# A change to a kernel

A Trainium2 kernel in raw Bass. Each change is traced through the code before it is run; then its result is given, and at the end why.

## The inputs

The reference program's inputs, by name, type and shape:

~~~text
L0_attn_x: float32 [1, 2048, 128]
L0_attn_W_in: float32 [2564, 128]
L0_attn_dw_weight: float32 [256, 4]
L0_attn_dw_bias: float32 [256]
L0_attn_W_out: float32 [128, 256]
L0_attn_skip: float32 [256]
L0_attn_dt_bias: float32 [4]
L0_attn_theta_raw: float32 [4, 128]
L0_attn_k_raw: float32 [4, 128]
L0_ffn_router_w: float32 [128, 8]
L0_ffn_router_b: float32 [8]
L0_ffn_sw1: float32 [128, 256]
L0_ffn_sb1: float32 [256]
L0_ffn_sw2: float32 [256, 128]
L0_ffn_sb2: float32 [128]
L0_ffn_rw1: float32 [8, 128, 256]
L0_ffn_rb1: float32 [8, 256]
L0_ffn_rw2: float32 [8, 256, 128]
L0_ffn_rb2: float32 [8, 128]
~~~

## The kernel

This version passes the check below. Parts that the changes do not touch are left out, as marked.

~~~python
from contextlib import ExitStack
import concourse.bass as bass
from concourse import mybir
F32 = mybir.dt.float32
ALU = mybir.AluOpType
ACT = mybir.ActivationFunctionType
AX = mybir.AxisListType
T, DM = 2048, 128
NH, HD, NS = 4, 64, 128
DI = NH * HD
TAPS = 4
NE, NX, HF = 8, 9, 256
TS = 128
GT = 4
NT, NG = T // TS, T // (TS * GT)
KP = GT * NH
GC = GT * TS
SL = TS + 1
MID = TS // 2
PC = KP * SL
DT_MIN, DT_MAX = 1e-4, 0.1
E_MAX = 0.11
PI = 3.141592653589793
K_MAX = 0.5
EPS_LN, EPS_L2 = 1e-5, 1e-8
HALO = TAPS - 1
COL_Z, COL_U, COL_DT, COL_BC = 0, DI, 2 * DI, 2 * DI + NH
DS = MID // 2
SKIP_SLOT, EXPERT_SLOT, EXPERT_SLOTS, FILL_SLOT = 8, 9, 6, 43
MAT_OPS = 14
ROUTER_STAGES = 8
STEP_OPS = 2 * DS
UNITS = tuple((g, 0, GT) for g in range(NG - 1)) + ((NG - 1, 0, GT // 2), (NG - 1, GT // 2, GT))
EARLY, LAST = NG - 1, NG
ST = 4 * KP * 2
RING, CHUNK = 16, 8
CHUNKS = DS // CHUNK
CONV_AFTER = ((0, 3), (1, 6), (2, 8), (3, 8))
FILLS = ((0, 16), (16, 8), (24, 8))
FILL_OPS = 8 * len(FILLS)
PRODUCTS, COPIES, SUMS, NORMS, NORMS_C, TAIL, TAIL_T, OUT = 1, 2, 0, 2, 4, 4, 6, 7
MASK, UBAR, GATES, TILE_OUT, STATE_SUM, STATE = 2, 3, 5, 6, 7, 3
MID_STEPS = KP + OUT + 1
A_STATS, A_XN, A_XNT = KP - 2, KP - 1, KP
STEPS_OF = (MID_STEPS,) * (NG - 1) + (KP + 1,)
END = NT - 1
TURNED = NH * END
L_U, L_Z = KP + 4, KP + 6
P_FIRST = (KP + 1, KP + 2)
F_INV, F_BETA, F_DEN, F_ALPHA = KP + 2, KP + 3, KP + 3, KP + 5
(F_STATS, F_XN, F_XNT, F_LOGITS, F_EXP, F_LOG1P, F_ROWS, F_BCAST, F_LOG, F_SCAN, F_CENTRE) = (
    0, 2, 3, 5, 6, 7, 8, 9, 13, 15, 17)
F_LOG_HEADS = F_BCAST + 2
def due(g, k, lag):
    c, r = divmod(k - lag - (NH - 1), NH)
    return [GT * g + c] if r == 0 and 0 <= c < GT else []
def view(t, offset, *dims):
    full = t[:]
    return bass.AP(tensor=full.tensor, offset=full.offset + offset,
                   ap=[list(full.ap[0])] + [[s, n] for s, n in dims])
def build(nc, x, w_inT, dw_wT, dw_bT, w_outT, skipT_in, dt_bias, theta_rawT, k_rawT,
          router_w, router_b, sw1, sb1T, sw2, sb2, rw1, rb1T, rw2, rb2, out):
    ctx = ExitStack()
    with ctx:
        def sb(name, *shape, dtype=F32):
            return ctx.enter_context(nc.sbuf_tensor(name, list(shape), dtype))
        def sem(name):
            return ctx.enter_context(nc.semaphore(name))
# ... lines 69 to 85 left out
        before = sb("before", 128, NE, NE)
# ... lines 87 to 100 left out
        ab = sb("ab", NS, 2 * PC)
        DTN = 1
        szT = sb("szT", 128, 2, GC)
        uT = sb("uT", 128, 2, GC)
        us = sb("us", 128, GT, DI)
        pr = sb("pr", NS, 4 * PC)
        hist = sb("hist", NS, RING * ST)
        start = sb("start", NS, ST)
        tp = sb("tp", NS, 2 * ST)
        tf = [sb(f"tf{i}", 128, GT * NE * NE) for i in range(2)]
        dtr = tf[1][0:KP, 0:TS]
        lraw, lx, le, lp0, lp1 = (tf[0][:, i * KP:(i + 1) * KP] for i in range(5))
        lp = [lp0, lp1]
        sqs = sb("sqs", NS, 2 * 4 * TS)
        squares = lambda t, i: t[:, i * 4 * TS:(i + 1) * 4 * TS].rearrange("p (j t) -> p j t", j=4)
        sq = [squares(sqs, 0), squares(sqs, 1), squares(hist, 0), squares(hist, 1), squares(hist, 2)]
        NSQ = len(sq)
        mm = [sb(f"mm{i}", NS, 4, 2, TS) for i in range(2)]
        big = sb("big", 128, 16 * 2 * TS)
        part = lambda i: big[:, i * 2 * TS:(i + 1) * 2 * TS].rearrange("p (i t) -> p i t", i=2)
# ... lines 121 to 156 left out
        def bank(name):
            return ctx.enter_context(nc.psum_tensor(name, [128, 512], F32))
        BC = [bank("BC0"), bank("BC1")]
        GV = [bank("GV0"), bank("GV1")]
        G_COLS, V_COLS = slice(0, TS), slice(TS, 3 * TS)
        RR = bank("RR")
        OO = bank("OO")
        YY = [RR, OO]
        HB = [bank("HB0"), bank("HB1")]
        ld_x = [sem(f"ld_x{g}") for g in range(NG)]
        ld_s, ld_u, ld_w, ld_f, st_out = sem("ld_s"), sem("ld_u"), sem("ld_w"), sem("ld_f"), sem("st_out")
        cst, cst_g, prep, prep_a = sem("cst"), sem("cst_g"), sem("prep"), sem("prep_a")
        taps_done = sem("taps_done")
        ln_var, ln_rstd, ln_xn = sem("ln_var"), sem("ln_rstd"), sem("ln_xn")
        h_ready, h_free = sem("h_ready"), sem("h_free")
        dt_e, dt_exp, dt_done = sem("dt_e"), sem("dt_exp"), sem("dt_done")
        den_done, ln_den, lcum, de_done, ab_done = (sem(s) for s in
                                                    ("den_done", "ln_den", "lcum", "de_done", "ab_done"))
        skip_done = sem("skip_done")
        inv_done = sem("inv_done")
        tr_done, x_done = sem("tr_done"), sem("x_done")
        inv_den, beta_done = sem("inv_den"), sem("beta_done")
        mat_f, mat_p, mat_d, mat_e, step, conv, fill = (sem(s) for s in
            ("mat_f", "mat_p", "mat_d", "mat_e", "step", "conv", "fill"))
        bc_ready, sq_done, vc_done, mul_done, wv_done = (sem(s) for s in
            ("bc_ready", "sq_done", "vc_done", "mul_done", "wv_done"))
        gv_done, gm_done, vt_done, ub_done, gate_done = (sem(s) for s in
            ("gv_done", "gm_done", "vt_done", "ub_done", "gate_done"))
        r_done, tail_done, rts_done, rt_done, z_done, y1_done, op_done, x2_done, xi_done = (sem(s) for s in
            ("r_done", "tail_done", "rts_done", "rt_done", "z_done", "y1_done", "op_done", "x2_done",
# ... lines 187 to 190 left out
        def coef2(f, kind, second):
            slot = MID + 1 + second if f else MID - second
            return view(ab, kind * PC + slot, (SL, KP), (2 if f else -2, DS))
        c1 = lambda f, second: coef2(f, 1 - f, second)
        c2 = lambda f, second: coef2(f, f, second)
        def entry(f, row, operand):
            comp = lambda role: f if role == "x" else 1 - f
            return view(big, ((2 * f + comp(operand)) * 2 + comp(row)) * DS * KP, (DS, KP), (1, DS))
        scr = lambda f, i: view(mm[f], i * DS * KP, (DS, KP), (1, DS))
        scr_x = lambda f: view(hist, f * DS * KP, (DS, KP), (1, DS))
        def fill_part(fill_op, scratch, i0, n, part):
            row = lambda f, comp, out: view(pr, comp * 2 * PC + (MID + 2 * i0 + out if f else MID - 2 * i0 - out),
                                            (SL, 2 * KP), (2 if f else -2, n))
            coef = lambda f, kind: view(ab, kind * PC + (MID + 1 + 2 * i0 if f else MID - 2 * i0),
                                        (SL, KP), (0, 2), (2 if f else -2, n))
            tmp = lambda f: view(scratch[f], 0, (n, 2 * KP), (1, n))
            what, f = divmod(part, 2)
            if what == 0:
                fill_op(tmp(f), coef(f, 1 - f), row(f, 1 - f, 0), ALU.mult)
            if what == 1:
                fill_op(row(f, f, 1), row(f, f, 0), tmp(f), ALU.subtract)
            if what == 2:
                fill_op(tmp(f), coef(f, f), row(f, f, 1), ALU.mult)
            if what == 3:
                fill_op(row(f, 1 - f, 1), row(f, 1 - f, 0), tmp(f), ALU.add)
        HC = GT * MID
# ... lines 217 to 223 left out
        def ln_index(kind, g):
            if kind == LN1:
                return max(2 * g - 1, 0)
            return 2 * g + 2 if g < NG - 1 else NG + g
# ... lines 228 to 231 left out
        USE = {}
        def plan(*name):
            USE[name] = len(USE)
        def plan_early(g, k):
            if k == F_XNT:
                plan("xnT", g)
            if k == F_LOGITS:
                plan("logits", g)
            if k == F_ROWS:
                plan("rows", g)
            if 0 <= k - F_BCAST < NH:
                plan("bcast", g, k - F_BCAST)
# ... lines 244 to 296 left out
            def dma_x(g):
                if g >= 3:
                    sp.wait_ge(st_out, 16 * (g - 2))
                sp.dma_start(xr[g % 3][:], xv[g]).then_inc(ld_x[g], 16)
# ... lines 301 to 330 left out
        LD_S, LD_U, LD_W, LD_F = 3 * 16, 2 * 16, 4 * 16, 11 * 16
        @block.tensor
        def _(pe):
            uses = [0]
            def h_bank(*name):
                n = USE[name]
                assert n == uses[0]
                uses[0] += 1
                if n >= 2:
                    pe.wait_ge(h_free, n - 1)
                return HB[n % 2]
            def norm_T(kind, g):
                pe.wait_ge(ln_xn, ln_index(kind, g) + 1)
                hb = h_bank("xnT" if kind == LN1 else "xnT2", g)
                for c in range(*(UNITS[g][1:] if kind == LN2 else (0, GT))):
                    last = pe.transpose(hb[:, c * TS:(c + 1) * TS], xn[:, c, :], ident[:])
                last.then_inc(h_ready, 1)
# ... lines 348 to 371 left out
            def u_part(g, i, j, hb):
                o = i * 2 * TS
                for k in range(TAPS):
                    last = pe.matmul(hb[:, j * 2 * TS:(j + 1) * 2 * TS], taps[:, k, j * 128:(j + 1) * 128],
                                     xnTs[g % 2][:, o + k:o + k + 2 * TS], start=(k == 0), stop=(k == TAPS - 1))
                return last
# ... lines 378 to 398 left out
            def router(u):
                pe.wait_ge(h_free, h_read_of("xnT2", u))
                hb = h_bank("router", u)
                for c in range(*UNITS[u][1:]):
                    last = pe.matmul(hb[:, NE * c:NE * c + NE], xnT2[:, c * TS:(c + 1) * TS], rw[:],
                                     start=True, stop=True)
                last.then_inc(h_ready, 1)
            def router_T(u):
                pe.wait_ge(w9_done, u + 1)
                hb = h_bank("w9T", u)
                for c in range(*UNITS[u][1:]):
                    last = pe.transpose(hb[0:NX, c * TS:(c + 1) * TS], w9[:, c, :], ident[:])
                last.then_inc(h_ready, 1)
# ... lines 412 to 426 left out
            def expert_out(u, e):
                pe.wait_ge(h_free, h_read_of("hidden", u, e, 1) if whole(u) else h_read_of("hidden", u, e))
                g, c0, c1 = UNITS[u]
                n = u * NX + e
                h = hh_of(u, n)
                if e >= 2:
                    pe.wait_ge(acc, acc_before(u, e - 1))
                elif u == EARLY:
                    pe.wait_ge(gm_done, NT * NH)
                    pe.wait_ge(vt_done, TURNED)
                yb = banks_of(u)[n % 2]
                for c in range(c0, c1):
                    to = slice((c - c0) * TS, (c - c0 + 1) * TS)
                    for i in range(2):
                        last = pe.matmul(yb[:, to], h[:, i, to], w2[:, e, i, :],
                                         start=(i == 0), stop=(i == 1 and e != NE))
                    if e == NE:
                        last = pe.matmul(yb[:, to], w9T[:, c * TS:(c + 1) * TS], b2[:], start=False, stop=True)
                last.then_inc(y_ready, 1)
            def proj(q):
                g, k = divmod(q, KP)
                c, h = divmod(k, NH)
                if q >= 2:
                    pe.wait_ge(mul_done, q - 1)
                b = BC[q % 2]
                xt = xnTs[g % 2][:, HALO + c * TS:HALO + (c + 1) * TS]
                for j in range(4):
                    col = COL_BC + h * 4 * NS + (0, 2, 1, 3)[j] * NS
                    last = pe.matmul(b[:, j * TS:(j + 1) * TS], winT[:, col:col + NS], xt, start=True, stop=True)
                last.then_inc(bc_ready, 1)
            def sums(tile):
                q = NH * tile
                hb = h_bank("sums", tile)
                pe.wait_ge(sq_done, q + NH)
                for i in range(2):
                    for h in range(NH):
                        last = pe.matmul(hb[32 * h:32 * h + 1, 0:2 * TS], ones[:],
                                         sq[(q + h) % NSQ][:, 2 * i:2 * i + 2, :], start=(i == 0), stop=(i == 1))
                last.then_inc(h_ready, 1)
# ... lines 466 to 477 left out
            def norms_back(tile):
                pe.wait_ge(h_free, h_read_of("sums", tile))
                hb = h_bank("norms", tile)
                for i in range(2):
                    last = pe.transpose(hb[:, i * TS:(i + 1) * TS], rrow[:, i, :], ident[:])
                last.then_inc(h_ready, 1)
            def norms_C(tile):
                pe.wait_ge(inv_done, tile + 1)
                hb = h_bank("normsC", tile)
                for h in range(NH):
                    last = pe.matmul(hb[h % 2 * HD:(h % 2 + 1) * HD, h // 2 * TS:(h // 2 + 1) * TS],
                                     rinv[:, 1, h:h + 1].broadcast_to([128, HD]), ident[:], start=True, stop=True)
                last.then_inc(h_ready, 1)
# ... lines 491 to 519 left out
            def tail_T(tile):
                pe.wait_ge(rts_done, tile + 1)
                for i in range(2):
                    for j in range(2):
                        last = pe.transpose(RR[:, i * DI + j * 128:i * DI + (j + 1) * 128], rts[:, j, i, :], ident[:])
                last.then_inc(rt_done, 1)
            def op(tile):
                g, c = divmod(tile, GT)
                pe.wait_ge(skip_done, g + 1)
                pe.wait_ge(y1_done, tile + 1)
                for i in range(2):
                    pe.matmul(OO[:, 2 * TS:2 * TS + DM], uT[:, i, c * TS:(c + 1) * TS], woT[:, i, :],
                              start=(i == 0), stop=False)
                for i in range(2):
                    last = pe.matmul(OO[:, 2 * TS:2 * TS + DM], y1[tile % 2][:, i, :], woT[:, i, :],
                                     start=False, stop=(i == 1))
                last.then_inc(op_done, 1)
# ... lines 537 to 547 left out
            for g in range(NG):
                for k in range(STEPS_OF[g]):
                    for tile in due(g, k, OUT):
                        op(tile)
                    if 2 <= k + 1 < KP:
                        proj(KP * g + k + 1)
                    if g + 1 < NG and k in P_FIRST:
                        proj(KP * (g + 1) + P_FIRST.index(k))
                    for tile in due(g, k, NORMS):
                        norms_back(tile)
                    for tile in due(g, k, NORMS_C):
                        norms_C(tile)
                    for tile in due(g, k, TAIL):
                        tail(tile)
# ... lines 562 to 586 left out
                        if e == NE:
                            router_T(g)
                        hidden(g, e)
                        if e:
                            expert_out(g, e - 1)
                    expert_out(g, NE)
            norms_back(END)
            tail_T(END - 1)
            router(EARLY)
            op(END - 1)
            norms_C(END)
            hidden(EARLY, 0)
            tail(END)
# ... lines 600 to 620 left out
        def _(act):
            uses = [0]
            def h_read(*name):
                n = USE[name]
                assert n == uses[0]
                uses[0] += 1
                act.wait_ge(h_ready, n + 1)
                return HB[n % 2]
            by_tile = lambda t: t.rearrange("p (c t) -> p c t", c=GT)
            def front_early(g, k):
# ... lines 631 to 648 left out
                if 0 <= k - F_BCAST < NH:
                    h = k - F_BCAST
                    hb = h_read("bcast", g, h)
                    if h == 0 and g:
                        act.wait_ge(de_done, NH + g - 1)
                        act.wait_ge(fill, FILL_OPS * g)
                    act.activation(den_of(h), hb[:].rearrange("p (c f t) -> p c f t", c=GT, f=2), ACT.Identity,
                                   bias=kvec[:, h:h + 1], scale=avec[:, h:h + 1])
                    act.activation(view(ab, DTN + h * SL, (NH * SL, GT), (1, TS)), by_tile(hb[:]), ACT.Copy)\
                        .then_inc(h_free, 1)
                if g == 0 and 0 <= k - F_LOG_HEADS < NH:
                    h = k - F_LOG_HEADS
                    act.wait_ge(den_done, h + 1)
# ... lines 662 to 665 left out
            def head_powers():
                for h in range(NH):
                    act.wait_ge(lcum, h + 1)
                    act.activation(powers_of(PC, h), logs_of(h), ACT.Exp, scale=-1.0).then_inc(inv_den, 1)
                    act.activation(powers_of(0, h), logs_of(h), ACT.Exp).then_inc(de_done, 1)
            def inverse_den(g):
                act.wait_ge(lcum, NH + 2 * g)
                act.wait_ge(wv_done, KP * g)
                for f in range(2):
                    last = act.activation(powers_at(PC, f), logs_at(f), ACT.Exp, scale=-1.0)
                last.then_inc(inv_den, 1)
            def running_den(g):
                for f in range(2):
                    last = act.activation(powers_at(0, f), logs_at(f), ACT.Exp)
                last.then_inc(de_done, 1)
# ... lines 681 to 694 left out
                if what == "us":
                    if g:
                        act.wait_ge(ub_done, before)
                    last = act.activation(us[:, 2 * i:2 * i + 2, :], hb[:].rearrange("p (c d) -> p c d", c=2), ACT.Copy)
                last.then_inc(h_free, 1)
            def convert(g, n):
                act.wait_ge(step, STEP_OPS * g + 2 * CHUNK * (n + 1))
                if g and n == 0:
                    act.wait_ge(mul_done, KP * g)
                    act.wait_ge(tr_done, g)
                for f in range(2):
                    slot = MID + (2 * CHUNK * n + 2 if f else -2 * CHUNK * n - 2)
                    last = act.activation(view(pr, slot, (SL, 4 * KP), (2 if f else -2, CHUNK)),
                                          view(hist, n * CHUNK % RING * ST + f * 4 * KP, (1, 4 * KP), (ST, CHUNK)),
                                          ACT.Copy)
                last.then_inc(conv, 1)
            def pair(q):
                act.wait_ge(bc_ready, q + 1)
                if q and q % KP == 0:
                    act.wait_ge(y_ready, NX * (q // KP))
                b = BC[q % 2]
                if q >= NSQ:
                    act.wait_ge(h_ready, h_read_of("sums", (q - NSQ) // NH))
                if q % KP == 0:
                    act.wait_ge(conv, CHUNKS * (q // KP + 1))
                act.activation(sq[q % NSQ], b[:].rearrange("p (j t) -> p j t", j=4), ACT.Square).then_inc(sq_done, 1)
            def vt_copy(q):
                act.wait_ge(gv_done, q + 1)
                if q >= 8:
                    act.wait_ge(tail_done, (q - 8) // NH + 1)
                act.activation(vts[q % 8][:], GV[q % 2][:, V_COLS].rearrange("p (i n) -> p i n", i=2), ACT.Copy)\
                    .then_inc(vt_done, 1)
            def sums_copy(tile):
                hb = h_read("sums", tile)
                if tile:
                    act.wait_ge(h_free, h_read_of("norms", tile - 1))
                act.activation(rrow[:], hb[:, 0:2 * TS].rearrange("p (j t) -> p j t", j=2), ACT.Copy)\
                    .then_inc(h_free, 1)
            def norms_copy(tile):
                hb = h_read("norms", tile)
                if tile:
                    act.wait_ge(inv_done, tile)
                act.activation(nsq[:], view(hb, 0, (TS, 2), (32, NH)), ACT.Identity, bias=eps_l2[:]).then_inc(h_free, 1)
            def norms_C_copy(tile):
                hb = h_read("normsC", tile)
                if tile:
                    act.wait_ge(gate_done, tile)
                act.activation(rcb[:], hb[:, 0:2 * TS].rearrange("p (i t) -> p i t", i=2), ACT.Copy)\
                    .then_inc(h_free, 1)
            def rts_copy(tile):
                act.wait_ge(r_done, tile + 1)
                if tile:
                    act.wait_ge(rt_done, tile)
                act.activation(rts[:], RR[:].rearrange("p (j i n) -> p j i n", j=2, i=2), ACT.Copy)\
                    .then_inc(rts_done, 1)
            def norm2(u):
                hb = h_read("xnT2", u)
                g, c0, c1 = UNITS[u]
                if 0 < u < LAST:
                    act.wait_ge(y_ready, NX * u)
                act.activation(xnT2[:, c0 * TS:c1 * TS], hb[:, c0 * TS:c1 * TS], ACT.Copy).then_inc(h_free, 1)
            def router_read(u):
                hb = h_read("router", u)
                g, c0, c1 = UNITS[u]
                act.activation(lg[:, c0:c1], hb[:, c0 * NE:c1 * NE].rearrange("p (c e) -> p c e", e=NE), ACT.Copy)\
                    .then_inc(h_free, 1)
            def router_exp(u):
                g, c0, c1 = UNITS[u]
                act.wait_ge(lg_c, u + 1)
                act.activation(el[:, c0:c1], ls[:, c0:c1], ACT.Exp).then_inc(el_done, 1)
            def router_T(u):
                hb = h_read("w9T", u)
                cols = slice(UNITS[u][1] * TS, UNITS[u][2] * TS)
                act.activation(w9T[:, cols], hb[0:NX, cols], ACT.Copy).then_inc(h_free, 1)
# ... lines 769 to 859 left out
        def _(dve):
            chain = [0]
            def link(ins):
                chain[0] += 1
                ins.then_inc(dve_chain, 1)
                dve.wait_ge(dve_chain, chain[0])
            def norm_stats(kind, u):
# ... lines 867 to 875 left out
                link(last)
                dve.tensor_scalar(mv[:, c0:c1, 1], mv[:, c0:c1, 1], EPS_LN, None, ALU.add).then_inc(ln_var, 1)
            def norm_apply(kind, u):
                g, c0, c1 = UNITS[u] if kind == LN2 else (u, 0, GT)
# ... lines 880 to 922 left out
            def denominators(g, h):
                dve.wait_ge(h_free, h_read_of("bcast", g, h))
                dve.tensor_tensor(den_of(h), den_of(h), view(ab, DTN + h * SL, (NH * SL, GT), (MID, 2), (1, MID)),
                                  ALU.mult).then_inc(den_done, 1)
            def head_sums(h):
                dve.wait_ge(ln_den, h + 1)
                for f in range(2):
                    run = view(lden, NH * HC + h * HC if f else (h + 1) * HC - 1, (1 if f else -1, HC))
                    last = dve.tensor_tensor_scan(run, keep[:, 0:HC], run, 0.0, ALU.mult, ALU.add if f else ALU.subtract)
                last.then_inc(lcum, 1)
# ... lines 933 to 944 left out
            def beta(g):
                dve.wait_ge(inv_den, NH + g)
                dve.tensor_tensor(view(ab, PC + 1, (SL, KP), (1, TS)), view(de, PC + 1, (SL, KP), (1, TS)),
                                  view(ab, DTN, (SL, KP), (1, TS)), ALU.mult).then_inc(beta_done, 1)
            def alpha(g):
                dve.wait_ge(beta_done, NH + g)
                dve.wait_ge(de_done, NH + g)
                for h in range(NH):
                    last = dve.scalar_tensor_tensor(out=view(ab, h * SL + 1, (NH * SL, GT), (1, TS)),
                                                    in0=view(de, h * SL, (NH * SL, GT), (1, TS)),
                                                    scalar=avec[:, h:h + 1],
                                                    in1=view(ab, DTN + h * SL, (NH * SL, GT), (1, TS)),
                                                    op0=ALU.mult, op1=ALU.mult)
                last.then_inc(ab_done, 1)
            W0 = 2 * PC
            issued = [0]
            def step_op(*args):
                if issued[0]:
                    dve.wait_ge(step, issued[0])
                dve.tensor_tensor(*args).then_inc(step, 1)
                issued[0] += 1
            def identity_states():
                for op in range(2):
                    for col in range(2):
                        one = 1.0 if op == col else 0.0
                        dve.memset(view(start, 2 * KP * op + col, (4 * KP, 2), (2, KP)), one)
                        last = dve.memset(view(pr, W0 * op + SL * col + MID, (2 * SL, KP), (1, 1)), one)
                return last
            def first_matrices():
                def after(n):
                    dve.wait_ge(mat_f, n)
                dve.wait_ge(ab_done, 1)
                for f in range(2):
                    dve.tensor_tensor(scr(f, 0), c1(f, 0), c2(f, 0), ALU.mult).then_inc(mat_f, 1)
                for f in range(2):
                    dve.tensor_tensor(scr_x(f), c1(f, 1), c2(f, 0), ALU.mult).then_inc(mat_f, 1)
                for f in range(2):
                    after(1 + f)
                    dve.tensor_scalar(scr(f, 1), scr(f, 0), -1.0, 1.0, ALU.mult, ALU.add).then_inc(mat_f, 1)
                for f in range(2):
                    after(3 + f)
                    dve.tensor_scalar(entry(f, "x", "x"), scr_x(f), -1.0, 1.0, ALU.mult, ALU.add).then_inc(mat_f, 1)
                for f in range(2):
                    after(5 + f)
                    dve.tensor_tensor(scr(f, 0), c1(f, 1), scr(f, 1), ALU.mult).then_inc(mat_f, 1)
                for f in range(2):
                    after(7 + f)
                    dve.tensor_tensor(scr_x(f), c2(f, 1), entry(f, "x", "x"), ALU.mult).then_inc(mat_f, 1)
                for f in range(2):
                    after(9 + f)
                    dve.scalar_tensor_tensor(out=entry(f, "x", "v"), in0=scr(f, 0), scalar=-1.0, in1=c1(f, 0),
                                             op0=ALU.mult, op1=ALU.subtract).then_inc(mat_f, 1)
                for f in range(2):
                    after(11 + f)
                    dve.tensor_tensor(entry(f, "v", "x"), c2(f, 0), scr_x(f), ALU.add).then_inc(mat_f, 1)
                for f in range(2):
                    after(13 + f)
                    dve.tensor_tensor(scr(f, 0), c2(f, 1), entry(f, "x", "v"), ALU.mult).then_inc(mat_f, 1)
                for f in range(2):
                    after(17 + f)
                    dve.tensor_tensor(entry(f, "v", "v"), scr(f, 1), scr(f, 0), ALU.add).then_inc(mat_f, 1)
                after(20)
            def matrices(g, part):
                def after(n):
                    dve.wait_ge(mat_d, MAT_OPS * (g - 1) + n)
                if part == 0:
                    dve.wait_ge(ab_done, g + 1)
                    dve.wait_ge(wv_done, KP * g)
                    dve.wait_ge(h_ready, h_read_of("sums", GT * g - 1))
                    for f in range(2):
                        dve.tensor_tensor(scr(f, 0), c1(f, 0), c2(f, 0), ALU.mult).then_inc(mat_d, 1)
                    dve.tensor_tensor(scr_x(1), c1(1, 1), c2(1, 0), ALU.mult).then_inc(mat_d, 1)
                if part == 1:
                    for f in range(2):
                        after(1 + f)
                        dve.tensor_scalar(scr(f, 1), scr(f, 0), -1.0, 1.0, ALU.mult, ALU.add).then_inc(mat_d, 1)
                    after(3)
                    dve.tensor_scalar(entry(1, "x", "x"), scr_x(1), -1.0, 1.0, ALU.mult, ALU.add).then_inc(mat_d, 1)
                    for f in range(2):
                        after(4 + f)
                        dve.tensor_tensor(scr(f, 0), c1(f, 1), scr(f, 1), ALU.mult).then_inc(mat_d, 1)
                    after(6)
                    dve.tensor_tensor(scr_x(1), c2(1, 1), entry(1, "x", "x"), ALU.mult).then_inc(mat_d, 1)
                if part == 2:
                    for f in range(2):
                        after(7 + f)
                        dve.scalar_tensor_tensor(out=entry(f, "x", "v"), in0=scr(f, 0), scalar=-1.0, in1=c1(f, 0),
                                                 op0=ALU.mult, op1=ALU.subtract).then_inc(mat_d, 1)
                    after(9)
                    dve.tensor_tensor(entry(1, "v", "x"), c2(1, 0), scr_x(1), ALU.add).then_inc(mat_d, 1)
                    for f in range(2):
                        after(10 + f)
                        dve.tensor_tensor(scr(f, 0), c2(f, 1), entry(f, "x", "v"), ALU.mult).then_inc(mat_d, 1)
                    for f in range(2):
                        after(13 + f)
                        dve.tensor_tensor(entry(f, "v", "v"), scr(f, 1), scr(f, 0), ALU.add).then_inc(mat_e, 1)
                    after(MAT_OPS)
                    dve.wait_ge(mat_e, 2 * g)
                    dve.wait_ge(mat_p, g)
            def step_products(i):
                now = (i - 1) % RING * ST if i else 0
                step_op(view(tp, 0, (2 * KP, 8), (1, 2 * KP)), view(big, i, (DS, 8 * KP), (0, 2)),
                        view(hist if i else start, now, (2 * KP, 4), (0, 2), (1, 2 * KP)), ALU.mult)
            def step_sums(g, i):
                if i >= RING and i % CHUNK == 0:
                    dve.wait_ge(conv, CHUNKS * g + (i - RING) // CHUNK + 1)
                step_op(view(hist, i % RING * ST, (4 * KP, 2), (1, 4 * KP)),
                        view(tp, 0, (8 * KP, 2), (1, 4 * KP)),
                        view(tp, 4 * KP, (8 * KP, 2), (1, 4 * KP)), ALU.add)
            filled = [0]
            def fill_op(*args):
                if filled[0] >= 2:
                    dve.wait_ge(fill, filled[0] - 1)
                dve.tensor_tensor(*args).then_inc(fill, 1)
                filled[0] += 1
            def skip_gate(g):
                if g == 0:
                    dve.wait_ge(ld_w, LD_W)
                dve.wait_ge(h_free, h_read_of("us", g, 1))
                for i in range(2):
                    last = dve.scalar_tensor_tensor(out=uT[:, i, :], in0=uT[:, i, :], scalar=skipT[:, i:i + 1],
                                                    in1=szT[:, i, :], op0=ALU.mult, op1=ALU.mult)
                last.then_inc(skip_done, 1)
            def pair(q):
                o = (q % KP) * SL
                dve.wait_ge(sq_done, q + 1)
                v = view(BC[q % 2], 2 * TS, (TS, 2), (1, TS))
                dve.tensor_tensor(v, v, view(de, o, (PC + 1, 2), (1, TS)), ALU.mult).then_inc(vc_done, 1)
            def causal_g(q):
                dve.wait_ge(gv_done, q + 1)
                dve.wait_ge(vt_done, min(q + 1, TURNED))
                if q >= 8:
                    dve.wait_ge(tail_done, (q - 8) // NH + 1)
                dve.tensor_tensor(gts[q % 8], GV[q % 2][:, G_COLS], causal[:], ALU.mult).then_inc(gm_done, 1)
            def products(q):
                o = (q % KP) * 2 * SL
                if q >= 2:
                    dve.wait_ge(wv_done, q - 1)
                dve.wait_ge(vc_done, q + 1)
                m, y = mm[q % 2], BC[q % 2]
                dve.tensor_tensor(m[:, 0:2], view(y, TS, (TS, 2), (0, 2), (1, TS)),
                                  view(pr, o + 1, (-1, 2), (SL, 2), (1, TS)), ALU.mult)
                dve.tensor_tensor(m[:, 2:4], view(y, 0, (3 * TS, 2), (0, 2), (1, TS)),
                                  view(pr, W0 + o + 1, (0, 2), (SL, 2), (1, TS)), ALU.mult).then_inc(mul_done, 1)
            def state_sum(tile):
                dve.wait_ge(rt_done, tile + 1)
                if tile:
                    dve.wait_ge(xi_done, tile + 1)
                dve.tensor_tensor(zz[:], xi[tile % 2][:], RR[:].rearrange("p (i d) -> p i d", i=2), ALU.add)\
                    .then_inc(z_done, 1)
            def state(tile):
# ... lines 1096 to 1103 left out
                dve.wait_ge(x_done, tile)
                dve.tensor_tensor(xi[tile % 2][:], x1[:], x2[:], ALU.add).then_inc(xi_done, 1)
            def tile_out(tile):
                dve.wait_ge(tail_done, tile + 1)
                dve.wait_ge(gate_done, tile + 1)
                if tile >= 2:
                    dve.wait_ge(op_done, tile - 1)
                dve.tensor_tensor(y1[tile % 2][:], OO[:, 0:2 * TS].rearrange("p (i t) -> p i t", i=2),
                                  gate[tile % 2][:], ALU.mult).then_inc(y1_done, 1)
            def residual(tile):
                dve.wait_ge(op_done, tile + 1)
                xg = xr[(tile // GT) % 3][:, tile % GT, :]
                dve.tensor_tensor(xg, OO[:, 2 * TS:2 * TS + DM], xg, ALU.add).then_inc(x2_done, 1)
                g, c = divmod(tile, GT)
                if c and (g, c) != UNITS[LAST][:2]:
                    dve.wait_ge(x2_done, tile)
                    dve.bn_stats(stats[:, c - 1, :], xr[(tile // GT) % 3][:, c - 1, :])
            def router_max(u):
                g, c0, c1 = UNITS[u]
                at, n = slice(c0, c1), c1 - c0
                dve.wait_ge(h_free, h_read_of("router", u))
                link(dve.tensor_tensor(lg[:, at], lg[:, at], view(rb, 0, (0, n), (1, NE)), ALU.add))
                link(dve.tensor_reduce(lm[:, at], lg[:, at], AX.X, ALU.max))
                dve.tensor_tensor(ls[:, at], lg[:, at], view(lm, c0, (1, n), (0, NE)), ALU.subtract).then_inc(lg_c, 1)
            def router_stage(u, stage):
                g, c0, c1 = UNITS[u]
# ... lines 1130 to 1135 left out
                if stage == 0:
                    dve.tensor_tensor(cmp[:, at], lj, li, ALU.is_gt)
                    dve.tensor_tensor(tie[:, at], lj, li, ALU.is_equal).then_inc(router_d, 1)
                if stage == 1:
                    dve.tensor_tensor(flat(tie), flat(tie), view(before, 0, (0, n), (1, NE * NE)), ALU.mult)\
                        .then_inc(router_d, 1)
                if stage == 2:
                    dve.tensor_tensor(cmp[:, at], cmp[:, at], tie[:, at], ALU.add).then_inc(router_d, 1)
                if stage == 3:
                    dve.tensor_reduce(rank[:, at], cmp[:, at], AX.X, ALU.add).then_inc(router_d, 1)
                if stage == 4:
                    dve.wait_ge(el_done, u + 1)
                    dve.tensor_reduce(esum[:, at], el[:, at], AX.X, ALU.add).then_inc(router_d, 1)
                if stage == 5:
                    dve.reciprocal(einv[:, at], esum[:, at]).then_inc(router_d, 1)
                if stage == 6:
                    dve.scalar_tensor_tensor(out=selw[:, at], in0=rank[:, at], scalar=1.5, in1=el[:, at],
# ... lines 1153 to 1159 left out
            def add_expert(u, e, c):
                g, c0, c1 = UNITS[u]
                n = u * NX + e
                if c == c0:
                    dve.wait_ge(y_ready, n + 1)
                if e == 0 and c == c0:
                    dve.wait_ge(w9_done, u + 1)
                yb = banks_of(u)[n % 2]
                if e:
                    dve.wait_ge(acc, acc_before(u, e - 1) + c - c0 + 1)
                xg = xr[g % 3][:, c, :]
                dve.scalar_tensor_tensor(out=xg, in0=yb[:, (c - c0) * TS:(c - c0 + 1) * TS], scalar=w9[:, c, e:e + 1],
                                         in1=xg, op0=ALU.mult, op1=ALU.add).then_inc(acc, 1)
            def add_half(u, e):
                for c in range(*UNITS[u][1:]):
                    add_expert(u, e, c)
            def between(g, slot):
                if g and slot < ROUTER_STAGES:
                    router_stage(g - 1, slot)
                if slot == SKIP_SLOT:
                    skip_gate(g)
                e, c = divmod(slot - EXPERT_SLOT, EXPERT_SLOTS)
                if g and 0 <= e < NX and c < GT:
                    add_expert(g - 1, e, c)
                n, late = divmod(slot - FILL_SLOT, EXPERT_SLOTS)
                if 0 <= n < 4 and late < 2:
                    if n == 0 and late == 0:
                        dve.wait_ge(conv, CHUNKS * g + FILLS[0][1] // CHUNK)
                    fill_part(fill_op, mm, *FILLS[0], 2 * n + late)
            dve.memset(ones[:], 1.0)
            dve.memset(mhalf[:], -0.5)
            dve.memset(eps_l2[:], EPS_L2)
            dve.memset(xnTs[0][:, 0:HALO], 0.0)
            identity_states()
            dve.memset(view(de, MID, (SL, 2 * KP), (1, 1)), 1.0)
# ... lines 1195 to 1216 left out
                head_sums(h - 1)
            head_sums(NH - 1)
            head_coefficients()
            first_matrices()
            for g in range(NG):
                for i in range(DS):
                    step_products(i)
                    between(g, 2 * i)
                    step_sums(g, i)
                    between(g, 2 * i + 1)
                for i0, n in FILLS[1:]:
                    dve.wait_ge(conv, CHUNKS * g + (i0 + n) // CHUNK)
                    for part in range(8):
                        fill_part(fill_op, mm, i0, n, part)
                dve.wait_ge(fill, FILL_OPS * (g + 1))
                for k in range(STEPS_OF[g]):
                    for tile in due(g, k, STATE_SUM):
                        if tile % GT < GT - 1:
                            state_sum(tile)
                    if k < KP:
                        pair(KP * g + k)
                    for tile in due(g, k, TILE_OUT):
# ... lines 1239 to 1295 left out
        def _(pool):
            chain = [0]
            def link(ins):
                chain[0] += 1
                ins.then_inc(pool_chain, 1)
                pool.wait_ge(pool_chain, chain[0])
            def rstd_of(n, c0=0, c1=GT):
                pool.wait_ge(ln_var, n + 1)
                if n:
                    pool.wait_ge(ln_xn, n)
                pool.tensor_tensor(rstd[:, c0:c1], mv[:, c0:c1, 1], mhalf[:, c0:c1], ALU.pow).then_inc(ln_rstd, 1)
# ... lines 1307 to 1323 left out
            def wv(q):
                pool.wait_ge(mul_done, q + 1)
                if q >= 8:
                    pool.wait_ge(tail_done, (q - 8) // NH + 1)
                m = mm[q % 2]
                pool.tensor_tensor(wt[q % 8][:], m[:, 0], m[:, 3], ALU.add)
                if q >= 2:
                    pool.wait_ge(gv_done, q - 1)
                pool.tensor_tensor(vt[q % 2][:], view(m, 5 * TS, (-3 * TS, 2), (1, TS)),
                                   view(m, 3 * TS, (TS, 2), (1, TS)), ALU.subtract).then_inc(wv_done, 1)
            def matrices(g):
                pool.wait_ge(ab_done, g + 1)
                pool.wait_ge(h_ready, h_read_of("sums", GT * g - 1))
                link(pool.tensor_tensor(scr_x(0), c1(0, 1), c2(0, 0), ALU.mult))
                link(pool.tensor_scalar(entry(0, "x", "x"), scr_x(0), -1.0, 1.0, ALU.mult, ALU.add))
                link(pool.tensor_tensor(scr_x(0), c2(0, 1), entry(0, "x", "x"), ALU.mult))
                pool.tensor_tensor(entry(0, "v", "x"), c2(0, 0), scr_x(0), ALU.add).then_inc(mat_p, 1)
            def ubar(tile):
                g, c = divmod(tile, GT)
                pool.wait_ge(h_free, h_read_of("norms", tile))
                pool.tensor_tensor(rinv[:].rearrange("p i h -> p (i h)"), nsq[:].rearrange("p i h -> p (i h)"),
                                   mhalf[:], ALU.pow).then_inc(inv_done, 1)
                pool.wait_ge(inv_done, tile + 1)
                link(pool.tensor_tensor(du[:], rinv[:, 0, :], dtts[g % 2][:, NH * c:NH * c + NH], ALU.mult))
                if tile >= 2:
                    pool.wait_ge(tail_done, tile - 1)
                pool.tensor_tensor(ub[tile % 2][:].rearrange("p (h d) -> p h d", h=NH),
                                   us[:, c, :].rearrange("p (h d) -> p h d", h=NH),
                                   view(du, 0, (1, NH), (0, HD)), ALU.mult).then_inc(ub_done, 1)
            def gates(tile):
                c = tile % GT
                pool.wait_ge(h_free, h_read_of("normsC", tile))
                if tile >= 2:
                    pool.wait_ge(y1_done, tile - 1)
                pool.tensor_tensor(gate[tile % 2][:], rcb[:], szT[:, :, c * TS:(c + 1) * TS], ALU.mult)\
                    .then_inc(gate_done, 1)
# ... lines 1360 to 1368 left out
            link(pool.affine_select(out=before[:], in_=before[:], compare_op=ALU.is_gt, fill=0.0, base=0,
                                    pattern=[[1, NE], [-1, NE]], channel_multiplier=0))
            pool.wait_ge(cst, 1)
            pool.memset(ew[:], 0.0).then_inc(cst_g, 1)
            rstd_of(0)
            for g in range(NG):
                for k in range(MID_STEPS):
                    for tile in due(g, k, UBAR):
                        ubar(tile)
                    for tile in due(g, k, GATES):
                        gates(tile)
                    if k == 1:
                        crossings(g)
# ... lines 1382 to 1391 left out
def kernel(**inputs):
# ... lines 1393 to 1407 left out
    arrays, args = {}, {}
    for name, v in laid.items():
        v = np.ascontiguousarray(v)
        arrays[f"in_{name}"] = v
        args[name] = nc.dram_tensor(f"in_{name}", v.shape, mybir.dt.from_np(v.dtype), kind="ExternalInput").ap()
    args["out"] = nc.dram_tensor("out_0", (1, T, DM), F32, kind="ExternalOutput").ap()
# ... lines 1414 to 1417 left out
~~~

## The check

Each version is built for the chip and then run in the instruction-level simulator with its race detector on. The run must end, and the outputs must be finite and agree with the reference within bounds. A version can fail by a data race, a semaphore race, a deadlock, NaN or inf, wrong values, a read of memory that it has not written, or a refusal by the build. The simulator fills memory that was never written with NaN and refuses most reads of bytes that still belong to an earlier tile.

## Change 1, to the kernel above

~~~diff
--- before.py
+++ after.py
@@ -26,18 +26,21 @@
 HALO = TAPS - 1
 COL_Z, COL_U, COL_DT, COL_BC = 0, DI, 2 * DI, 2 * DI + NH
 DS = MID // 2
-SKIP_SLOT, EXPERT_SLOT, EXPERT_SLOTS, FILL_SLOT = 8, 9, 6, 43
+SKIP_SLOT, EXPERT_SLOT, EXPERT_SLOTS = 8, 9, 6
 MAT_OPS = 14
 ROUTER_STAGES = 8
-STEP_OPS = 2 * DS
+STEP_OPS = 3 * DS
 UNITS = tuple((g, 0, GT) for g in range(NG - 1)) + ((NG - 1, 0, GT // 2), (NG - 1, GT // 2, GT))
 EARLY, LAST = NG - 1, NG
 ST = 4 * KP * 2
-RING, CHUNK = 16, 8
+CHUNK = 4
 CHUNKS = DS // CHUNK
-CONV_AFTER = ((0, 3), (1, 6), (2, 8), (3, 8))
-FILLS = ((0, 16), (16, 8), (24, 8))
-FILL_OPS = 8 * len(FILLS)
+CONV_AFTER = ((0, 2), (1, 3), (2, 5), (3, 6), (4, 7), (5, 8), (6, 8), (7, 8))
+POOL_FILLS = ((0, 8), (8, 8), (16, 8))
+LAST_FILL = (24, 8)
+FILL_OPS = 8
+POOL_FILL_OPS = 8 * len(POOL_FILLS)
+FREE_AFTER = (6, 7)
 PRODUCTS, COPIES, SUMS, NORMS, NORMS_C, TAIL, TAIL_T, OUT = 1, 2, 0, 2, 4, 4, 6, 7
 MASK, UBAR, GATES, TILE_OUT, STATE_SUM, STATE = 2, 3, 5, 6, 7, 3
 MID_STEPS = KP + OUT + 1
@@ -46,7 +49,6 @@
 END = NT - 1
 TURNED = NH * END
 L_U, L_Z = KP + 4, KP + 6
-P_FIRST = (KP + 1, KP + 2)
 F_INV, F_BETA, F_DEN, F_ALPHA = KP + 2, KP + 3, KP + 3, KP + 5
 (F_STATS, F_XN, F_XNT, F_LOGITS, F_EXP, F_LOG1P, F_ROWS, F_BCAST, F_LOG, F_SCAN, F_CENTRE) = (
     0, 2, 3, 5, 6, 7, 8, 9, 13, 15, 17)
@@ -104,9 +106,9 @@
         uT = sb("uT", 128, 2, GC)
         us = sb("us", 128, GT, DI)
         pr = sb("pr", NS, 4 * PC)
-        hist = sb("hist", NS, RING * ST)
+        hist = sb("hist", NS, 4 * 4 * TS)
         start = sb("start", NS, ST)
-        tp = sb("tp", NS, 2 * ST)
+        tpA = sb("tpA", NS, ST)
         tf = [sb(f"tf{i}", 128, GT * NE * NE) for i in range(2)]
         dtr = tf[1][0:KP, 0:TS]
         lraw, lx, le, lp0, lp1 = (tf[0][:, i * KP:(i + 1) * KP] for i in range(5))
@@ -163,6 +165,9 @@
         OO = bank("OO")
         YY = [RR, OO]
         HB = [bank("HB0"), bank("HB1")]
+        ring = [BC[1], GV[0], BC[0]]
+        tpB = GV[1]
+        state_at = lambda i: (ring[i // CHUNK % len(ring)], i % CHUNK * ST)
         ld_x = [sem(f"ld_x{g}") for g in range(NG)]
         ld_s, ld_u, ld_w, ld_f, st_out = sem("ld_s"), sem("ld_u"), sem("ld_w"), sem("ld_f"), sem("st_out")
         cst, cst_g, prep, prep_a = sem("cst"), sem("cst_g"), sem("prep"), sem("prep_a")
@@ -176,8 +181,8 @@
         inv_done = sem("inv_done")
         tr_done, x_done = sem("tr_done"), sem("x_done")
         inv_den, beta_done = sem("inv_den"), sem("beta_done")
-        mat_f, mat_p, mat_d, mat_e, step, conv, fill = (sem(s) for s in
-            ("mat_f", "mat_p", "mat_d", "mat_e", "step", "conv", "fill"))
+        mat_f, mat_p, mat_d, mat_e, step, conv, fill, fill_p = (sem(s) for s in
+            ("mat_f", "mat_p", "mat_d", "mat_e", "step", "conv", "fill", "fill_p"))
         bc_ready, sq_done, vc_done, mul_done, wv_done = (sem(s) for s in
             ("bc_ready", "sq_done", "vc_done", "mul_done", "wv_done"))
         gv_done, gm_done, vt_done, ub_done, gate_done = (sem(s) for s in
@@ -198,12 +203,12 @@
             return view(big, ((2 * f + comp(operand)) * 2 + comp(row)) * DS * KP, (DS, KP), (1, DS))
         scr = lambda f, i: view(mm[f], i * DS * KP, (DS, KP), (1, DS))
         scr_x = lambda f: view(hist, f * DS * KP, (DS, KP), (1, DS))
-        def fill_part(fill_op, scratch, i0, n, part):
+        def fill_part(fill_op, at, i0, n, part):
             row = lambda f, comp, out: view(pr, comp * 2 * PC + (MID + 2 * i0 + out if f else MID - 2 * i0 - out),
                                             (SL, 2 * KP), (2 if f else -2, n))
             coef = lambda f, kind: view(ab, kind * PC + (MID + 1 + 2 * i0 if f else MID - 2 * i0),
                                         (SL, KP), (0, 2), (2 if f else -2, n))
-            tmp = lambda f: view(scratch[f], 0, (n, 2 * KP), (1, n))
+            tmp = lambda f: view(mm[f], at, (n, 2 * KP), (1, n))
             what, f = divmod(part, 2)
             if what == 0:
                 fill_op(tmp(f), coef(f, 1 - f), row(f, 1 - f, 0), ALU.mult)
@@ -448,6 +453,8 @@
                 c, h = divmod(k, NH)
                 if q >= 2:
                     pe.wait_ge(mul_done, q - 1)
+                if k < 2:
+                    pe.wait_ge(conv, CHUNKS * g + FREE_AFTER[k])
                 b = BC[q % 2]
                 xt = xnTs[g % 2][:, HALO + c * TS:HALO + (c + 1) * TS]
                 for j in range(4):
@@ -551,8 +558,6 @@
                         op(tile)
                     if 2 <= k + 1 < KP:
                         proj(KP * g + k + 1)
-                    if g + 1 < NG and k in P_FIRST:
-                        proj(KP * (g + 1) + P_FIRST.index(k))
                     for tile in due(g, k, NORMS):
                         norms_back(tile)
                     for tile in due(g, k, NORMS_C):
@@ -590,6 +595,8 @@
                         if e:
                             expert_out(g, e - 1)
                     expert_out(g, NE)
+                    for q in range(2):
+                        proj(KP * (g + 1) + q)
             norms_back(END)
             tail_T(END - 1)
             router(EARLY)
@@ -652,6 +659,7 @@
                     if h == 0 and g:
                         act.wait_ge(de_done, NH + g - 1)
                         act.wait_ge(fill, FILL_OPS * g)
+                        act.wait_ge(fill_p, POOL_FILL_OPS * g)
                     act.activation(den_of(h), hb[:].rearrange("p (c f t) -> p c f t", c=GT, f=2), ACT.Identity,
                                    bias=kvec[:, h:h + 1], scale=avec[:, h:h + 1])
                     act.activation(view(ab, DTN + h * SL, (NH * SL, GT), (1, TS)), by_tile(hb[:]), ACT.Copy)\
@@ -698,14 +706,15 @@
                     last = act.activation(us[:, 2 * i:2 * i + 2, :], hb[:].rearrange("p (c d) -> p c d", c=2), ACT.Copy)
                 last.then_inc(h_free, 1)
             def convert(g, n):
-                act.wait_ge(step, STEP_OPS * g + 2 * CHUNK * (n + 1))
+                last_read = 2 if n + 1 < CHUNKS else 0
+                act.wait_ge(step, STEP_OPS * g + 3 * CHUNK * (n + 1) + last_read)
                 if g and n == 0:
                     act.wait_ge(mul_done, KP * g)
                     act.wait_ge(tr_done, g)
                 for f in range(2):
                     slot = MID + (2 * CHUNK * n + 2 if f else -2 * CHUNK * n - 2)
                     last = act.activation(view(pr, slot, (SL, 4 * KP), (2 if f else -2, CHUNK)),
-                                          view(hist, n * CHUNK % RING * ST + f * 4 * KP, (1, 4 * KP), (ST, CHUNK)),
+                                          view(state_at(n * CHUNK)[0], f * 4 * KP, (1, 4 * KP), (ST, CHUNK)),
                                           ACT.Copy)
                 last.then_inc(conv, 1)
             def pair(q):
@@ -957,12 +966,6 @@
                                                     op0=ALU.mult, op1=ALU.mult)
                 last.then_inc(ab_done, 1)
             W0 = 2 * PC
-            issued = [0]
-            def step_op(*args):
-                if issued[0]:
-                    dve.wait_ge(step, issued[0])
-                dve.tensor_tensor(*args).then_inc(step, 1)
-                issued[0] += 1
             def identity_states():
                 for op in range(2):
                     for col in range(2):
@@ -1041,16 +1044,23 @@
                     after(MAT_OPS)
                     dve.wait_ge(mat_e, 2 * g)
                     dve.wait_ge(mat_p, g)
-            def step_products(i):
-                now = (i - 1) % RING * ST if i else 0
-                step_op(view(tp, 0, (2 * KP, 8), (1, 2 * KP)), view(big, i, (DS, 8 * KP), (0, 2)),
-                        view(hist if i else start, now, (2 * KP, 4), (0, 2), (1, 2 * KP)), ALU.mult)
+            def step_products(g, i):
+                if g or i:
+                    dve.wait_ge(step, STEP_OPS * g + 3 * i)
+                now, o = state_at(i - 1) if i else (start, 0)
+                for operand, to in enumerate((tpA, tpB)):
+                    dve.tensor_tensor(view(to, 0, (1, ST)),
+                                      view(now, o + operand * 2 * KP, (4 * KP, 2), (0, 2), (1, 2 * KP)),
+                                      view(big, i + operand * 2 * KP * DS, (4 * KP * DS, 2), (DS, 2 * KP), (0, 2)),
+                                      ALU.mult).then_inc(step, 1)
             def step_sums(g, i):
-                if i >= RING and i % CHUNK == 0:
-                    dve.wait_ge(conv, CHUNKS * g + (i - RING) // CHUNK + 1)
-                step_op(view(hist, i % RING * ST, (4 * KP, 2), (1, 4 * KP)),
-                        view(tp, 0, (8 * KP, 2), (1, 4 * KP)),
-                        view(tp, 4 * KP, (8 * KP, 2), (1, 4 * KP)), ALU.add)
+                n = i // CHUNK - len(ring)
+                if n >= 0 and i % CHUNK == 0:
+                    dve.wait_ge(conv, CHUNKS * g + n + 1)
+                to, o = state_at(i)
+                dve.wait_ge(step, STEP_OPS * g + 3 * i + 2)
+                dve.tensor_tensor(view(to, o, (1, ST)), view(tpB, 0, (1, ST)), view(tpA, 0, (1, ST)), ALU.add)\
+                    .then_inc(step, 1)
             filled = [0]
             def fill_op(*args):
                 if filled[0] >= 2:
@@ -1181,11 +1191,6 @@
                 e, c = divmod(slot - EXPERT_SLOT, EXPERT_SLOTS)
                 if g and 0 <= e < NX and c < GT:
                     add_expert(g - 1, e, c)
-                n, late = divmod(slot - FILL_SLOT, EXPERT_SLOTS)
-                if 0 <= n < 4 and late < 2:
-                    if n == 0 and late == 0:
-                        dve.wait_ge(conv, CHUNKS * g + FILLS[0][1] // CHUNK)
-                    fill_part(fill_op, mm, *FILLS[0], 2 * n + late)
             dve.memset(ones[:], 1.0)
             dve.memset(mhalf[:], -0.5)
             dve.memset(eps_l2[:], EPS_L2)
@@ -1220,15 +1225,15 @@
             first_matrices()
             for g in range(NG):
                 for i in range(DS):
-                    step_products(i)
+                    step_products(g, i)
                     between(g, 2 * i)
                     step_sums(g, i)
                     between(g, 2 * i + 1)
-                for i0, n in FILLS[1:]:
-                    dve.wait_ge(conv, CHUNKS * g + (i0 + n) // CHUNK)
-                    for part in range(8):
-                        fill_part(fill_op, mm, i0, n, part)
+                dve.wait_ge(conv, CHUNKS * (g + 1))
+                for part in range(8):
+                    fill_part(fill_op, 0, *LAST_FILL, part)
                 dve.wait_ge(fill, FILL_OPS * (g + 1))
+                dve.wait_ge(fill_p, POOL_FILL_OPS * (g + 1))
                 for k in range(STEPS_OF[g]):
                     for tile in due(g, k, STATE_SUM):
                         if tile % GT < GT - 1:
@@ -1338,6 +1343,17 @@
                 link(pool.tensor_scalar(entry(0, "x", "x"), scr_x(0), -1.0, 1.0, ALU.mult, ALU.add))
                 link(pool.tensor_tensor(scr_x(0), c2(0, 1), entry(0, "x", "x"), ALU.mult))
                 pool.tensor_tensor(entry(0, "v", "x"), c2(0, 0), scr_x(0), ALU.add).then_inc(mat_p, 1)
+            filled = [0]
+            def fill_op(*args):
+                if filled[0] >= 2:
+                    pool.wait_ge(fill_p, filled[0] - 1)
+                pool.tensor_tensor(*args).then_inc(fill_p, 1)
+                filled[0] += 1
+            def fills(g):
+                for i0, n in POOL_FILLS:
+                    pool.wait_ge(conv, CHUNKS * g + (i0 + n) // CHUNK)
+                    for part in range(8):
+                        fill_part(fill_op, 4 * TS, i0, n, part)
             def ubar(tile):
                 g, c = divmod(tile, GT)
                 pool.wait_ge(h_free, h_read_of("norms", tile))
@@ -1372,6 +1388,7 @@
             pool.memset(ew[:], 0.0).then_inc(cst_g, 1)
             rstd_of(0)
             for g in range(NG):
+                fills(g)
                 for k in range(MID_STEPS):
                     for tile in due(g, k, UBAR):
                         ubar(tile)
~~~

### Trace

1. The diff, hunk by hunk.
 - Constants: CHUNK 8→4, CHUNKS 4→8, STEP_OPS 64→96, new CONV_AFTER, POOL_FILLS, LAST_FILL, FREE_AFTER; RING, FILLS, FILL_SLOT and P_FIRST go.
 - Buffers: hist becomes 4*4*TS; tp (256 columns) becomes tpA (128).
 - PSUM: `ring = [BC[1], GV[0], BC[0]]`, `tpB = GV[1]`, `state_at`.
 - Semaphore fill_p; `fill_part` takes a column offset into mm.
 - PE: proj waits on conv for k<2; the early proj pair moves behind `expert_out(g, NE)`.
 - ACT: bcast also waits fill_p; convert reads PSUM with a new step count.
 - DVE: the step is two products and one sum; interleaved fills go and one last fill remains.
 - Pool: `fills(g)` opens each group.

2. Sizes. KP=16, SL=129, MID=64, PC=2064, DS=32, ST=128. A chunk is 4*128 = 512 fp32, exactly one bank. hist was 16*128 = 2048 columns and stays 2048, so `squares(hist, 2)` (ends at 1536) and `scr_x(1)` (ends at 1024) fit. SBUF shrinks by 128 columns.

3. Is the split product the same arithmetic? big is laid out f, operand, row, unit, step: an entry is DS*KP columns. The new view starts at `i + operand * 2 * KP * DS`, steps f by 4*KP*DS, then walks 32 (row, unit) pairs, each repeated twice for the column. The state view starts at `o + operand * 2 * KP`, steps f by 64, repeats for row, walks 32 (unit, column). Both flatten to f, row, unit, column: 128 elements, written flat. The sum tpB + tpA then has the old tp order per f. The three views have different dims of equal count, as the old call had (8×32, 128×2, 4×2×32). The values agree.

4. Operand legality. Products read at most one PSUM tensor (`now`, when i > 0) and one SBUF (`big`); the sum reads tpB in PSUM and tpA in SBUF. The Trainium skill allows VectorE one tensor input from PSUM, and fp32 output there is a legal 4-byte write. Convert is ScalarE reading PSUM. Pool's fills touch only pr, ab and mm, all SBUF. No refusal follows.

5. Counts on step. Group g, step i: products bring step to 96g+3i+2, the sum to 96g+3i+3. Products wait 96g+3i, so the previous sum has landed and tpA/tpB have been read. The sum waits 96g+3i+2. For g=1, i=0 the wait is 96, the end of group 0. Only DVE increments step, so no other increment can meet these waits.

6. Convert against DVE in the same bank. Chunks 0..7 use BC1, GV0, BC0, BC1, GV0, BC0, BC1, GV0. Convert(0) waits 96g+12+2 = 96g+14: both products of i=4, the last readers of BC1's state 3. Middle, n=3: 96g+50, products of i=16. Last: 96g+96, all sums. Writing back: i=12 waits conv 8g+1, i=16 waits 8g+2, i=28 waits 8g+5, each the chunk that last held that bank. So ACT reads a bank only while DVE has moved to another.

7. PE against the ring. `proj` k=0 writes BC0 after conv 8g+6, that is chunk 5, BC0's last use. k=1 writes BC1 after 8g+7, chunk 6. GV0's last chunk is 7; ACT's `pair` at q%KP==0 waits conv 8(g+1), and sq_done leads to vc_done, mul_done and wv_done before G/V work could use the new products. The PE lines writing GV are left out; their operands wt and vt come from wv.

8. Do the previous group's readers of these banks finish first? BC: DVE's `pair` waits sq_done for ACT, and `matrices` part 0 waits wv_done 16g, which Pool gives only after mul_done. GV: `causal_g` waits vt_done q+1 (TURNED=60 binds only in the last group), and `tile_out` waits tail_done of the last tile at k=21 of 24. Step i=0 of the next group lies behind these.

9. Could the in-order queues block? CONV_AFTER's loop is in left-out ACT lines; reading it as "convert n after expert e", run one group. `add_expert` e begins at slot 9+6e, so e=7 starts at i=25 and e=8 at i=28.
 - Convert(0) after e=2 needs products i=4: no expert needed.
 - Convert(2) after e=5 needs i=12: adds 0..2 at most, plus no conv.
 - Convert(4) after e=7 needs i=20: adds up to e=5, and conv 2 at i=16, already given.
 - Convert(6) after e=8 needs i=28: add 7, and conv 4 at i=24.
 - Convert(7) needs add 8 and conv 5 at i=28; both are earlier on their queues.
 PE's `expert_out(e)` needs add e-2, so gelu(e) needs at most add e-4. No circle appears.

10. The moved proj. It follows `expert_out(g, NE)`, which needs add 7 only. DVE's add 8 needs that expert's y_ready, issued before the proj waits. PE may then sit until conv 8(g+1)+6, which depends on ACT and DVE alone. The bank order of `h_bank` does not change, since proj takes no HB.

11. Group 0's proj(0) and proj(1) are issued in left-out PE lines before the loop, and now wait conv 6 and 7. Does anything DVE needs during group 0's steps stand behind them on PE? `skip_gate(0)` at slot 8 waits h_free for "us". If the u and us work were behind proj(0), PE would wait for conv 6, DVE would stop at i=4, and conv would stop short of 6. The printed lines do not show that order, so this remains an open risk, not a finding.

12. Pool fills. Fill (0,8) reads even slots 64..78, states up to 6, and waits conv 8g+2, states 0..7. (8,8) reads to state 14 after conv 4; (16,8) to state 22 after conv 6; DVE's (24,8) waits conv 8. Fills write odd slots, converts even ones, so later converts do not touch them. Op j waits fill_p ≥ j-1, so op j-2 on the same f has finished: that covers tmp's write-after-read and the read-after-write.

13. Scratch in mm. Pool uses columns 512..767, DVE 0..255; scr(f, 1) at 512 was last read before DVE's `mat_e` wait (in group 0, before `after(20)` on `mat_f`), ahead of the steps. The next writer of mm, `products`, comes after `dve.wait_ge(fill_p, 24*(g+1))`. ab is protected by the new ACT wait, `POOL_FILL_OPS * g`, before bcast overwrites it. Earlier `wv` reads of mm are closed by wv_done 16g in `matrices`.

14. Does `fills(g)` on Pool hold up work the steps need? It waits conv 8g+6, so any Pool work for group g's steps must be earlier on its queue. `matrices(g)` and the second norm's rstd of group g-1 are in partly left-out Pool lines; the printed lines do not place them after `fills(g)`. `crossings(g)` at k=1 is left out too, including whether it waits for odd slots.

15. Weighing. Values, step counts, bank handover and fill dependencies close. The riskiest printed access is PE writing BC0 for the next group while the ring is still running; `pe.wait_ge(conv, CHUNKS * g + FREE_AFTER[k])` with convert's `last_read` closes it. The remaining risk is a hang through unseen queue placement in group 0 or on Pool. The forecast is a pass.

Verdict before the run: it passes the check (chance of passing: 74 in 100).

### Result

The version passed the check. It also gave the right result on a Trainium2 chip.

## Why change 1 passed

A near version failed with a data race:

~~~text
PsumBankConflict: PSUM bank conflict (core 0): Activation READ(BC1) and the earlier DVE READ(BC1) both use PSUM bank 1, partitions 0-31, and nothing orders them: the earlier instruction is DVE instruction #104 and engine Activation is only synchronized with DVE instructions through #102.
Prior Instruction I-3945 : DVE TensorTensor out=[dt.float32@GV1_set:[[512, 128], [1, 128]]] in=[dt.float32@BC1_set+416:[[512, 128], [64, 2], [0, 2], [1, 32]], dt.float32@big_set+1028:[[4096, 128], [2048, 2], [32, 32], [0, 2]]] op=AluOpType.mult  update:S[step]++1
[cut]
~~~

From that version to this one:

~~~diff
--- before.py
+++ after.py
@@ -707,5 +707,6 @@
                 last.then_inc(h_free, 1)
             def convert(g, n):
-                act.wait_ge(step, STEP_OPS * g + 3 * CHUNK * (n + 1))
+                last_read = 2 if n + 1 < CHUNKS else 0
+                act.wait_ge(step, STEP_OPS * g + 3 * CHUNK * (n + 1) + last_read)
                 if g and n == 0:
                     act.wait_ge(mul_done, KP * g)
~~~

`convert` on ScalarE reads a whole bank of states while VectorE still needs the last of them. State 3 sits in `BC[1]`, and both products of i=4 read it after the sum of i=3 has raised `step` to 12.

The near version waited for `3 * CHUNK * (n + 1)`, which is 12 for n=0. Its message names the second of those products: `BC1_set+416` is 3*128+32 and `big_set+1028` is 4+1024, so i=4, operand 1. It is DVE #104, while ScalarE was ordered only through #102. Both accesses are reads, yet the message reports a bank conflict. The Trainium skill says the same of the chip: two engines on one bank and quadrant collide, reads against reads included. That rule decides the case.

`last_read = 2` raises the wait to 14, past both products. VectorE then writes only other banks until `dve.wait_ge(conv, CHUNKS * g + n + 1)` lets it back. The same wait makes `conv` safe for PE: conv 6 implies step 74, the products of i=24, so BC0 has no reader left when `proj` writes it. For n=7 no later step of the group reads state 31, and the wait of 96 is the final sum.

The trace in hindsight. The forecast was right. Step 6 decided it, with 96g+14, 96g+50 and 96g+96, all of which recount correctly.

Step 10 is false twice. "needs add 7 only": `expert_out(g, NE)` has e=8 and waits `acc_before(u, 7)`, so adds through expert 6, as step 9's own rule e-2 gives. "PE may then sit until conv 8(g+1)+6": the second `proj` has k=1 and waits `FREE_AFTER[1]`, so 8(g+1)+7. Neither brings a cycle.

Step 9's reading of `CONV_AFTER`, step 11's placing of the group 0 `proj` calls and step 14's placing of Pool work rested on left-out lines. The run ended, so no hang followed from them in the simulator or in the chip run.

To carry over. When a recurrence's states move into PSUM and another engine copies a finished chunk out, check that the copy waits for the next step's reads of the chunk's last state as well as for its last write, because two engines reading one bank and quadrant collide too.
